# A change to a kernel

A Trainium2 kernel in raw Bass. Each change is traced through the code before it is run; then its result is given, and at the end why.

## The inputs

From the reference program:

~~~python
kernel_name = 'mk_macaron_d1_jaxref_r8_d5aca3'
_drawn_inputs = setup_inputs
def setup_inputs(seed: int=0):
    np.random.seed(seed)
    _w = jnp.asarray
    def _L0_attn_setup():
        import jax, jax.numpy as jnp
        import numpy as np
        EMBED = 128
        HEADS = 16
        HDIM = EMBED // HEADS
        B, S = (4, 512)
        key = jax.random.key(seed)
        ks = jax.random.split(key, 11)
        scale = 1.0 / np.sqrt(EMBED)
        def lin(k):
            return jax.random.uniform(k, (EMBED, EMBED), jnp.float32, -scale, scale)
        def bias(k):
            return jax.random.uniform(k, (EMBED,), jnp.float32, -scale, scale)
        return {'x': jax.random.normal(ks[0], (B, S, EMBED), jnp.float32), 'Wq': lin(ks[1]), 'bq': bias(ks[2]), 'Wk': lin(ks[3]), 'bk': bias(ks[4]), 'Wv': lin(ks[5]), 'bv': bias(ks[6]), 'Wg': lin(ks[7]), 'bg': bias(ks[8]), 'Wo': lin(ks[9]), 'bo': bias(ks[10])}
    _L0_attn_in = _L0_attn_setup()
    def _L0_ffn_setup():
        import jax, jax.numpy as jnp
        import numpy as np
        B, T, D, F, E = (4, 256, 128, 512, 8)
        key = jax.random.key(seed)
        k = jax.random.split(key, 7)
        x = jax.random.normal(k[0], (B, T, D), dtype=jnp.float32)
        wr = jax.random.normal(k[1], (D,), dtype=jnp.float32)
        br = jnp.zeros((), dtype=jnp.float32)
        W1 = jax.random.normal(k[2], (E, D, F), dtype=jnp.float32) * 0.02
        b1 = jnp.zeros((E, F), dtype=jnp.float32)
        W2 = jax.random.normal(k[3], (E, F, D), dtype=jnp.float32) * 0.02
        b2 = jnp.zeros((E, D), dtype=jnp.float32)
        return {'x': x, 'wr': wr, 'br': br, 'W1': W1, 'b1': b1, 'W2': W2, 'b2': b2}
    _L0_ffn_in = _L0_ffn_setup()
    _d = {'L0_attn_x': _L0_attn_in['x'], 'L0_attn_Wq': _L0_attn_in['Wq'], 'L0_attn_bq': _L0_attn_in['bq'], 'L0_attn_Wk': _L0_attn_in['Wk'], 'L0_attn_bk': _L0_attn_in['bk'], 'L0_attn_Wv': _L0_attn_in['Wv'], 'L0_attn_bv': _L0_attn_in['bv'], 'L0_attn_Wg': _L0_attn_in['Wg'], 'L0_attn_bg': _L0_attn_in['bg'], 'L0_attn_Wo': _L0_attn_in['Wo'], 'L0_attn_bo': _L0_attn_in['bo'], 'L0_ffn_wr': _L0_ffn_in['wr'], 'L0_ffn_br': _L0_ffn_in['br'], 'L0_ffn_W1': _L0_ffn_in['W1'], 'L0_ffn_b1': _L0_ffn_in['b1'], 'L0_ffn_W2': _L0_ffn_in['W2'], 'L0_ffn_b2': _L0_ffn_in['b2']}
    _x0 = _d['L0_attn_x']
    _d['L0_attn_x'] = jax.random.normal(jax.random.fold_in(jax.random.key(seed), 1), (8, 256, 128), dtype=_x0.dtype)
    del _x0
    return _d
def setup_inputs(seed=0):
    import zlib
    import numpy as np
    out = dict(_drawn_inputs(seed))
    spreads = {'L0_ffn_b1': (0.0, 0.1), 'L0_ffn_b2': (0.0, 0.1)}
    factors = {'L0_attn_bq': 4.332, 'L0_attn_bk': 3.913, 'L0_attn_bo': 47.369, 'L0_ffn_W1': 2.799}
    for name, (base, spread) in spreads.items():
        noise = np.random.default_rng([zlib.crc32(name.encode()), seed]).standard_normal(out[name].shape)
        drawn = base * np.exp(spread * noise) if base else spread * noise
        out[name] = jnp.asarray(drawn.astype(out[name].dtype))
    for name, factor in factors.items():
        out[name] = (out[name] * factor).astype(out[name].dtype)
    return out
~~~

## The kernel

This version passes the check below. Parts that the changes do not touch are left out, as marked.

~~~python
from contextlib import ExitStack
from itertools import chain, islice, zip_longest
import numpy as np
import concourse.bass as bass
from concourse import mybir
FP32, FP16, BF16 = mybir.dt.float32, mybir.dt.float16, mybir.dt.bfloat16
I32, U32 = mybir.dt.int32, mybir.dt.uint32
ALU = mybir.AluOpType
ACT = mybir.ActivationFunctionType
AX = mybir.AxisListType
P = 128
B, S, D = 8, 256, 128
E, F = 8, 512
TOKENS = B * S
TT = TOKENS // P
FC = F // P
NX = TT - 1
NT = E + NX
HT = 8
PER_BATCH = S // P
PARTS = ((0, 0, TT), (1, 0, HT), (1, HT, TT - PER_BATCH), (1, TT - PER_BATCH, TT))
HEAD = 8
BIAS_PARTS = 3
EPS = 1e-5
GROUPS = 4
GT = TT // GROUPS
SHARED = 1
ID, ROW, WIDE = D, D + 4, D + 4 + D
WIDTH = (D, WIDE)
W1, B1, B2, W2, BLOCK = 0, F, F + FC, F + FC + D, 2 * F + FC + D
COPY = W2
STAGED = 2 * E * F // COPY
XIN = 15
FIRST_ROWS = 9
YB = 10
AHEAD = 2
FIRST_GROUPS = (2, 3)
SPLIT = 2
EARLY = 4
FIRST_GATHERS = 3
def build(nc, x_d, wq_d, bq_d, wk_d, bk_d, wv_d, bv_d, wg_d, bg_d, wo_d, bo_d,
          wr_d, br_d, w1_d, b1_d, w2_d, b2_d, out_d, sorted_d, y_d):
    ctx = ExitStack()
    with ctx:
        def sb(name, shape, dt=FP32):
            return ctx.enter_context(nc.sbuf_tensor(name, shape, dt))
        def ps(name, shape, dt=FP32):
            return ctx.enter_context(nc.psum_tensor(name, shape, dt))
        def sem(name):
            return ctx.enter_context(nc.semaphore(name))
        norm = sb("norm", [P, TT, D])
        yin = sb("yin", [P, TT, D])
        rows = sb("rows", [P, TT, WIDE])
        xres = rows[:, :, ROW:WIDE]
        stage = sb("stage", [P, 2 * E * F])
        spare = sb("spare", [P, 28 * S])
        copies = [stage[:, r * COPY:(r + 1) * COPY] for r in range(STAGED)] \
            + [spare[:, r * COPY:(r + 1) * COPY] for r in range(NX - STAGED)]
        blocks = sb("blocks", [P, E, BLOCK])
        w1, w2 = blocks[:, :, W1:W1 + F], blocks[:, :, W2:W2 + F]
        b1raw, b2raw = sb("b1raw", [E * FC, P]), sb("b2raw", [1, E * D])
        wa = sb("wa", [P, 4, D])
        wo, bgh = sb("wo", [P, D]), sb("bgh", [P, 1])
        bias_rows, bias_hi, bias_mid = sb("bias_rows", [BIAS_PARTS, 4, D]), sb("bias_hi", [BIAS_PARTS, 4, D], BF16), sb("bias_mid", [BIAS_PARTS, 4, D], BF16)
        bias_sel, bias_parts = sb("bias_sel", [BIAS_PARTS, 4, D]), sb("bias_parts", [P, 5, D], BF16)
        bias_out = bias_parts[:, 3:5, :].rearrange("p a n -> p (a n)")
        wr_row, wr_all, wrsum = sb("wr_row", [1, D + 1]), sb("wr_all", [P, D + 1]), sb("wrsum", [P, 1])
        wrb, brb = wr_all[:, 0:D], wr_all[:, D:D + 1]
        ident32 = sb("ident32", [P, P])
        before = sb("before", [P, P], BF16)
        ones16, ones32 = sb("ones16", [P, S], BF16), sb("ones32", [P, P])
        headmask = sb("headmask", [P, P])
        expert_no, first_slot = sb("expert_no", [P, E, TT]), sb("first_slot", [P, E, TT])
        extra_base = sb("extra_base", [P, E])
        extra_no = sb("extra_no", [P, NX, E])
        minus_half, minus_one = sb("minus_half", [P, TT]), sb("minus_one", [P, 1])
        empty_row = sb("empty_row", [P, WIDE])
        stats = [sb(f"stats{k}", [P, TT, 6]) for k in range(3)]
        mv = [sb(f"mv{k}", [P, TT, 2]) for k in range(3)]
        var, varh = [sb(f"var{k}", [P, TT]) for k in range(3)], [sb(f"varh{k}", [P, TT]) for k in range(3)]
        rs0, rsq = [sb(f"rs0{k}", [P, TT]) for k in range(3)], [sb(f"rsq{k}", [P, TT]) for k in range(3)]
        rstd, shift = [sb(f"rstd{k}", [P, TT]) for k in range(3)], [sb(f"shift{k}", [P, TT]) for k in range(3)]
        dots = sb("dots", [P, TT])
        key, rk, rki, rgt = sb("key", [P, TT]), sb("rk", [P, TT]), sb("rki", [P, TT], I32), sb("rgt", [P, TT])
        rfl, rex = sb("rfl", [P, TT], I32), sb("rex", [P, TT], I32)
        onehot = sb("onehot", [P, E * TT], BF16)
        tot, scan, pre, rank = sb("tot", [P, E * TT]), sb("scan", [P, E * TT]), sb("pre", [P, E * TT]), sb("rank", [P, E * TT])
        beyond, newer0, newer, slot0, slot1, slot2, slot3 = (
            sb(n, [P, E * TT]) for n in ("beyond", "newer0", "newer", "slot0", "slot1", "slot2", "slot3"))
        PER_PART = range(len(PARTS))
        cnt, extra_end, past = ([sb(f"{n}{p}", shape) for p in PER_PART]
                                for n, shape in (("cnt", [P, E]), ("extra_end", [P, E]), ("past", [P, NX, E])))
        extra = [sb(f"extra{p}", [P, E], I32) for p in PER_PART]
        start, end0, newer_from, adj, adj_base, te_sum, te_before = (
            [sb(f"{n}{p}", [P, w]) for p in PER_PART]
            for n, w in (("start", E), ("end0", E), ("newer_from", E), ("adj", E), ("adj_base", E), ("te_sum", NX), ("te_before", NX)))
        cnti, cnt_new, rank_base0, rank_base, first_new, added_end, start0 = (
            sb(n, [P, E], I32 if n == "cnti" else FP32)
            for n in ("cnti", "cnt_new", "rank_base0", "rank_base", "first_new", "added_end", "start_diff"))
        te_new = sb("te_new", [P, NX])
        older0, older = sb("older0", [P, E * TT]), sb("older", [P, E * TT])
        posf, pos, pos1 = sb("posf", [P, TT]), sb("pos", [P, TT], I32), sb("pos1", [P, TT], I32)
        tile_of, row_of = sb("tile_of", [P, TT], I32), sb("row_of", [P, TT])
        row_no, tile_no, token_no = sb("row_no", [P, P], FP16), sb("tile_no", [P, TT, NT]), sb("token_no", [P, TT])
        row_hot, tile_hot = sb("row_hot", [P, TT, P], FP16), sb("tile_hot", [P, TT, NT], FP16)
        source = sb("source", [P, NT], I32)
        past_sum = sb("past_sum", [P, NX, 6])
        te = sb("te", [P, 2, NX + 1], I32)
        xin = sb("xin", [P, XIN, WIDE])
        xt = sb("xt", [P, 3, P])
        hid = sb("hid", [P, 3, FC, P])
        ybuf = sb("ybuf", [P, YB, D])
        nt_sb = sb("nt_sb", [P, 2, S])
        pair = lambda k: spare[:, 2 * S * k:2 * S * (k + 1)].rearrange("p (b n) -> p b n", b=2)
        qe, qt, gt, gat = (pair(k) for k in range(4))
        ke, kk, vv = (pair(k).rearrange("p b (t n) -> p b t n", t=PER_BATCH) for k in (4, 5, 6))
        kvm = sb("kvm", [P, 2, P])
        bank = [ps(f"bank{i}", [P, 512]) for i in range(8)]
        xt_ps = [bank[i][:, 0:P] for i in (0, 1)]
        h_ps = [bank[i][:].rearrange("p (c n) -> p c n", c=FC) for i in (2, 3, 7)]
        y_ps = [bank[i][:, 0:D] for i in (4, 5)]
        r_ps = bank[6][:, 0:2 * E * TT].rearrange("p (a n) -> p a n", a=2)
        b1_ps = bank[7][:, 0:E * FC]
        wr_ps = bank[3][:, 0:D + 1]
        b2_ps = [bank[i][:] for i in (4, 5)]
        source_ps = bank[6][:, 2 * E * TT:2 * E * TT + NT]
        nt_ps = bank[0][:, 0:S]
        q_ps, g_ps = bank[1][:, 0:S], bank[7][:, 0:S]
        kv_ps = bank[2][:].rearrange("p (t a n) -> p t a n", t=PER_BATCH, a=2)
        kvh_ps = bank[3][:, 0:P]
        at_ps = bank[4][:, 0:S]
        o_ps = bank[5][:, 0:S].rearrange("p (t n) -> p t n", t=PER_BATCH)
        NORM1 = [(t, PER_BATCH) for t in range(0, TT, PER_BATCH)]
        NORM0 = [(0, t, GT) for t in range(0, TT, GT)]
        ROOTS = NORM0 + [(1, t, m) for t, m in NORM1] \
            + [(2, 0, HT), (2, HT, TT - PER_BATCH - HT), (2, TT - PER_BATCH, PER_BATCH)]
        FIRST1, FIRST2 = GROUPS, GROUPS + len(NORM1)
        RSTD1, RSTD2 = 1, 1 + len(NORM1)
        norm1_of = lambda t: next(g for g, (t0, m) in enumerate(NORM1) if t0 <= t < t0 + m)
        TURNS = B + 2
        HALF_BATCHES = HT // PER_BATCH
        HALF_TURN = HALF_BATCHES + 2
        x_in = [sem(f"x_in{i}") for i in range(GROUPS)]
        y_in = [sem(f"y_in{i}") for i in range(len(NORM1))]
        route_in, wr_spread, wr_ready, b1_in, b2_in, w_in, wa_in = sem("route_in"), sem("wr_spread"), sem("wr_ready"), sem("b1_in"), sem("b2_in"), [[sem(f"w{i}_in{k}") for k in range(n)] for i, n in ((1, E // 2), (2, E // 2))], sem("wa_in")
        empty_set, filled = sem("empty_set"), sem("filled")
        rows_out, source_done, source_ready = sem("rows_out"), sem("source_done"), sem("source_ready")
        row_hot_ready = sem("row_hot_ready")
        products_ready, dots_summed = sem("products_ready"), sem("dots_summed")
        consts_done, dve_step, pool_step = sem("consts_done"), sem("dve_step"), sem("pool_step")
        b1_turned, b2_spread, bias_ready, wa_ready = sem("b1_turned"), sem("b2_spread"), sem("bias_ready"), sem("wa_ready")
        var_ready, pow_ready, rstd_ready = sem("var_ready"), sem("pow_ready"), sem("rstd_ready")
        row_ready = sem("row_ready")
        dispatched = [sem(f"dispatched{p}") for p in range(len(PARTS))]
        onehot_ready, ranked, routed, extra_ready, te_ready = sem("onehot_ready"), sem("ranked"), sem("routed"), sem("extra_ready"), sem("te_ready")
        L = [{n: sem(f"f{f}_{n}") for n in ("xt_done", "xt_copied", "h_done", "act_relu", "dve_relu", "y_done", "y_evac", "y_added")}
             for f in range(2)]
        xin_ready = [[sem(f"xin{f}_ready{u}") for u in range(XIN)] for f in range(2)]
        block_ready = [sem(f"block_ready{x}") for x in range(NX)]
        stored = [[sem(f"f{f}_stored{u}") for u in range(YB)] for f in range(2)]
        x1_ready = sem("x1_ready")
        n2_ready, n2_second, nt_done, nt_copied = sem("n2_ready"), sem("n2_second"), sem("nt_done"), sem("nt_copied")
        q_done, g_done, kv_done = sem("q_done"), sem("g_done"), sem("kv_done")
        qe_ready, q_ready, g_ready = sem("qe_ready"), sem("q_ready"), sem("g_ready")
        kev_ready, k_ready = sem("kev_ready"), sem("k_ready")
        kvh_done, kvm_ready, at_done, gated_ready = sem("kvh_done"), sem("kvm_ready"), sem("at_done"), sem("gated_ready")
        o_done, x2_ready = sem("o_done"), sem("x2_ready")
        block = ctx.enter_context(nc.Block())
        x_v = x_d.rearrange("b (h p) d -> p (b h) d", p=P)
        out_v = out_d.rearrange("b (h p) d -> p (b h) d", p=P)
        group = lambda i: slice(GT * i, GT * i + GT)
        def tile_weights(t):
            return blocks[:, t] if t < E else copies[t - E]
        def load_experts(f, engine):
            return nc.values_load_multi_w_load_instructions(te[0:1, f, 0:NX], engines=[engine], min_val=0, max_val=E - 1,
                skip_runtime_bounds_check_because="VectorE cuts these numbers to E - 1 where it writes them, and they are counts")[1]
        on_act = lambda t: t % 2 == 0
        def moved(k, places):
            return 16 * (k // places + 1)
        @block.sync
        def _(sp):
            for i in range(GROUPS):
                sp.dma_start(xres[:, group(i), :], x_v[:, group(i), :]).then_inc(x_in[i], 16)
                if i == 0:
                    sp.dma_start(wr_row[0:1, 0:D], wr_d.rearrange("(a n) -> a n", a=1)).then_inc(route_in, 16)
                    sp.dma_start(wr_row[0:1, D:D + 1], br_d).then_inc(route_in, 16)
            def attention_loads():
                for i, w in enumerate((wq_d, wg_d, wk_d, wv_d)):
                    sp.dma_start(wa[:, i, :], w).then_inc(wa_in, 16)
                sp.dma_start(wo[:], wo_d).then_inc(wa_in, 16)
                sp.dma_start(bgh[:], bg_d.rearrange("(n a) -> n a", a=1)).then_inc(wa_in, 16)
                for i, b in enumerate((bq_d, bk_d, bv_d, bo_d)):
                    sp.dma_start(bias_rows[:, i, :], b.rearrange("(a n) -> a n", a=1).to_broadcast([BIAS_PARTS, D])).then_inc(wa_in, 16)
            def weights(expert, x):
                sp.dma_start(copies[x], blocks[:, bass.ds(expert[x], 1), 0:COPY].rearrange("p a w -> p (a w)")
                             ).then_inc(block_ready[x], 16)
            def rows_in(t):
                if t >= XIN:
                    sp.wait_ge(L[1]["xt_done"], t - XIN + 1)
                    sp.wait_ge(stored[1][(t - XIN) % YB], moved(t - XIN, YB))
                sp.dma_start(xin[:, t % XIN, 0:WIDE], sorted_d[1][t * P:(t + 1) * P, :]).then_inc(xin_ready[1][t % XIN], 16)
# ... lines 202 to 225 left out
            sp.dma_start(sorted_d[1].rearrange("(p k) w -> p k w", p=P),
                         empty_row[:].rearrange("p (a w) -> p a w", a=1).to_broadcast([P, NT, WIDE])).then_inc(filled, 16)
            sp.wait_ge(routed, len(PARTS) + 1)
            expert = load_experts(1, mybir.EngineType.SP)
            for p, (f, t0, t1) in enumerate(PARTS):
                if f == 1:
                    sp.wait_ge(dispatched[p], 16 * (t1 - t0))
            for t in range(FIRST_ROWS):
                rows_in(t)
# ... lines 235 to 244 left out
        def _(pool):
            n = [0]
            G = nc.gpsimd
            def step(ins):
                n[0] += 1
                ins.then_inc(pool_step, 1)
                pool.wait_ge(pool_step, n[0])
            step(G.memset(empty_row[:], 0.0))
            G.memset(empty_row[:].bitcast(I32)[:, ID:ID + 1], TOKENS).then_inc(empty_set, 1)
            G.memset(minus_half[:], -0.5)
# ... lines 255 to 259 left out
            G.memset(bias_parts[:], 0.0)
            step(G.memset(headmask[:], 1.0))
            G.iota(rows[:].bitcast(I32)[:, :, ID:ID + 1], pattern=[[P, TT]], base=0, channel_multiplier=1)
            small = dict(channel_multiplier=0, allow_small_or_imprecise_dtypes=True)
# ... lines 264 to 274 left out
            hm = headmask[:].rearrange("p (g n) -> p g n", n=HEAD)
            step(G.affine_select(out=hm, in_=hm, compare_op=ALU.is_ge, fill=0.0, base=0,
                                 pattern=[[-HEAD, P // HEAD], [0, HEAD]], channel_multiplier=1))
            G.affine_select(out=hm, in_=hm, compare_op=ALU.is_ge, fill=0.0, base=HEAD - 1,
                            pattern=[[HEAD, P // HEAD], [0, HEAD]], channel_multiplier=-1).then_inc(consts_done, 1)
            def root(k):
                ln, t, m = ROOTS[k]
                pool.wait_ge(var_ready, k + 1)
                G.tensor_tensor(rs0[ln][:, t:t + m], var[ln][:, t:t + m], minus_half[:, t:t + m], ALU.pow
                                ).then_inc(pow_ready, 1)
            def gather_rows(t):
                if t >= XIN:
                    pool.wait_ge(L[0]["xt_done"], t - XIN + 1)
                G.indirect_dma_start(
                    xin[:, t % XIN, 0:D], None, y_d,
                    bass.IndirectOffsetOnAxis(ap=source[:, t:t + 1].bitcast(U32), axis=0)).then_inc(xin_ready[0][t % XIN], 16)
            def gather_y(j):
                G.indirect_dma_start(
                    yin[:, j, :], None, sorted_d[0],
                    bass.IndirectOffsetOnAxis(ap=pos[:, j:j + 1].bitcast(U32), axis=0)).then_inc(y_in[norm1_of(j)], 16)
            def dispatch(p, first=0, last=TT):
                f, t0, t1 = PARTS[p]
                pool.wait_ge(filled, 16)
                pool.wait_ge(routed, p + 1)
                for j in range(t0 + first, min(t0 + last, t1)):
                    pool.wait_ge(row_ready, B * f + j // PER_BATCH + 1)
                    G.indirect_dma_start(
                        sorted_d[f], bass.IndirectOffsetOnAxis(ap=pos1[:, j:j + 1].bitcast(U32), axis=0),
                        rows[:, j, :], None).then_inc(dispatched[p], 16)
            def collect(t):
                u = t % YB
                pool.wait_ge(L[1]["y_added"], t + 1)
                G.indirect_dma_start(
                    out_d.rearrange("b s d -> (b s) d"),
                    bass.IndirectOffsetOnAxis(ap=xin[:, t % XIN, ID:ID + 1].bitcast(U32), axis=0),
                    ybuf[:, u, :], None, bounds_check=TOKENS - 1, oob_is_err=False).then_inc(stored[1][u], 16)
            def products(g):
                pool.wait_ge(x_in[g], 16)
                pool.wait_ge(wr_ready, 1)
                G.tensor_tensor(norm[:, group(g), :], xres[:, group(g), :],
                                wrb.rearrange("p (a n) -> p a n", a=1).to_broadcast([P, GT, D]), ALU.mult
                                ).then_inc(products_ready, 1)
# ... lines 317 to 320 left out
            pool.wait_ge(extra_ready, 1)
            step(G.tensor_tensor(past[0][:], extra_no[:],
                                 extra_end[0][:].rearrange("p (a e) -> p a e", a=1).to_broadcast([P, NX, E]), ALU.subtract))
            step(G.tensor_scalar(past[0][:], past[0][:], 0.0, None, ALU.is_ge))
            step(G.tensor_tensor(past_sum[:, :, 0:4], past[0][:, :, 0:4], past[0][:, :, 4:8], ALU.add))
            step(G.tensor_tensor(past_sum[:, :, 4:6], past_sum[:, :, 0:2], past_sum[:, :, 2:4], ALU.add))
            step(G.tensor_tensor(te_sum[0][:], past_sum[:, :, 4], past_sum[:, :, 5], ALU.add))
            G.tensor_scalar(te[:, 0, 0:NX], te_sum[0][:], float(E - 1), None, ALU.min).then_inc(te_ready, 1)
            pool.wait_ge(source_ready, 1)
# ... lines 330 to 350 left out
        def _(act):
            A = nc.scalar
            def rows_normal(f, b):
                for j in range(PER_BATCH * b, PER_BATCH * (b + 1)):
                    ins = A.activation(rows[:, j, 0:D], xres[:, j, :], ACT.Identity, bias=shift[2 * f][:, j:j + 1],
                                       scale=rstd[2 * f][:, j:j + 1])
                ins.then_inc(row_ready, 1)
            def rows_to_memory(g):
                act.wait_ge(row_ready, (g + 1) * GT // PER_BATCH)
                act.dma_start(y_d.rearrange("(t p) d -> p t d", p=P)[:, group(g), :], rows[:, group(g), 0:D]).then_inc(rows_out, 16)
# ... lines 361 to 365 left out
            for b in range(B):
                rows_normal(0, b)
                if b % 2 == 0 and b > 0:
                    rows_to_memory(b // 2 - 1)
            rows_to_memory(GROUPS - 1)
            def ffn(f):
                s = L[f]
                def copy_turned(t):
                    act.wait_ge(s["xt_done"], t + 1)
                    if t >= 3:
                        act.wait_ge(s["h_done"], t - 2)
                    A.activation(xt[:, t % 3], xt_ps[t % 2], ACT.Copy).then_inc(s["xt_copied"], 1)
                def hidden(t):
                    w = tile_weights(t)
                    act.wait_ge(s["h_done"], t + 1)
                    if t >= 3:
                        act.wait_ge(s["y_done"], t - 2)
                    for c in range(FC):
                        ins = A.activation(hid[:, t % 3, c, :], h_ps[t % 3][:, c, :], ACT.Relu, bias=w[:, B1 + c:B1 + c + 1])
                    ins.then_inc(s["act_relu"], 1)
                if f == 0:
                    act.wait_ge(bias_ready, 1)
                copy_turned(0)
                for t in range(AHEAD):
                    copy_turned(t + 1)
                    if on_act(t):
                        hidden(t)
                for t in range(NT):
                    if t + AHEAD + 1 < NT:
                        copy_turned(t + AHEAD + 1)
                    if t + AHEAD < NT and on_act(t + AHEAD):
                        hidden(t + AHEAD)
            def attention_rows(b):
                act.wait_ge(rstd_ready, RSTD1 + 1 + norm1_of(PER_BATCH * b))
                for j in range(PER_BATCH * b, PER_BATCH * b + (1 if b < SPLIT else PER_BATCH)):
                    ins = A.activation(norm[:, j, :], xres[:, j, :], ACT.Identity, bias=shift[1][:, j:j + 1],
                                       scale=rstd[1][:, j:j + 1])
                ins.then_inc(n2_ready, 1)
            def copy_batch(b):
                act.wait_ge(nt_done, b + 1)
                if b >= 2:
                    act.wait_ge(kv_done, b - 1)
                    act.wait_ge(g_done, b - 1)
                A.activation(nt_sb[:, b % 2], nt_ps, ACT.Copy).then_inc(nt_copied, 1)
            ffn(0)
            attention_rows(0)
            copy_batch(0)
            for i in range(TURNS):
                k = i % 2
                if i < B:
# ... lines 416 to 433 left out
                if 1 <= i < B - 1:
                    copy_batch(i + 1)
                if i == HALF_TURN + 1:
                    act.wait_ge(rstd_ready, RSTD2 + 1)
                    rows_normal(1, 0)
                if i == HALF_TURN + 2:
                    for b in range(1, HALF_BATCHES):
                        rows_normal(1, b)
            for p, t0, t1 in ((p, t0, t1) for p, (f, t0, t1) in enumerate(PARTS) if p >= 2):
                act.wait_ge(rstd_ready, RSTD2 + p)
                for b in range(t0 // PER_BATCH, t1 // PER_BATCH):
# ... lines 445 to 447 left out
        def _(pe):
            MM, T = nc.tensor.matmul, nc.tensor.transpose
            def fill_wide(n):
                for _ in range(n):
                    MM(bank[3][:].rearrange("p (a n) -> p a n", a=4), ident32[:],
                       ident32[:].rearrange("p (a n) -> p a n", a=1).to_broadcast([P, 4, P]), start=True, stop=True)
            def rank_tokens(p):
                pe.wait_ge(onehot_ready, p + 1)
                n = E * (PARTS[p][2] - PARTS[p][1])
                MM(r_ps[:, 1, 0:n], ones16[:, 0:P], onehot[:, 0:n], start=True, stop=True)
                MM(r_ps[:, 0, 0:n], before[:], onehot[:, 0:n], start=True, stop=True).then_inc(ranked, 1)
            def find_sources():
                for j in range(TT):
                    pe.wait_ge(row_hot_ready, j + 1)
                    ins = MM(source_ps, row_hot[:, j, :], tile_hot[:, j, :], start=(j == 0), stop=(j == TT - 1))
                ins.then_inc(source_done, 1)
            def extra_experts(f):
                pe.wait_ge(te_ready, 1) if f == 0 else pe.wait_ge(routed, len(PARTS) + 1)
                return load_experts(f, mybir.EngineType.PE)
            def ffn(f, expert):
                s = L[f]
                def second_weights(t, c):
                    v = slice(W2 + c * D, W2 + (c + 1) * D)
                    if t < E:
                        return blocks[:, t, v]
                    return blocks[:, bass.ds(expert[t - E], 1), v].rearrange("p a n -> p (a n)")
                def turn(t):
                    pe.wait_ge(xin_ready[f][t % XIN], moved(t, XIN))
                    if t >= 2:
                        pe.wait_ge(s["xt_copied"], t - 1)
                    T(xt_ps[t % 2], xin[:, t % XIN, 0:D], ident32[:]).then_inc(s["xt_done"], 1)
                def hidden_ready(t):
                    pe.wait_ge(s["act_relu" if on_act(t) else "dve_relu"], t // 2 + 1)
                def first(t, c0=0, c1=FC):
                    w = tile_weights(t)
                    pe.wait_ge(s["xt_copied"], t + 1)
                    if t >= 3:
                        hidden_ready(t - 3)
                    if t < E:
                        if f == 0:
                            pe.wait_ge(w_in[0][t // 2], 16)
                    else:
                        x = t - E
                        pe.wait_ge(block_ready[x], 16 * (f + 1))
                    for c in range(c0, c1):
                        ins = MM(h_ps[t % 3][:, c, :], w[:, W1 + c * P:W1 + (c + 1) * P], xt[:, t % 3], start=True, stop=True)
                    if c1 == FC:
                        ins.then_inc(s["h_done"], 1)
                def second(t):
                    if f == 0 and t < E:
                        pe.wait_ge(w_in[1][t // 2], 32)
                    hidden_ready(t)
                    if t >= 2:
                        pe.wait_ge(s["y_evac"], t - 1)
                    for c in range(FC):
                        ins = MM(y_ps[t % 2], hid[:, t % 3, c, :], second_weights(t, c),
                                 start=(c == 0), stop=(c == FC - 1))
                    ins.then_inc(s["y_done"], 1)
                turn(0)
                for t in range(AHEAD):
                    if f == 0:
                        first(t, 0, FC // 2)
                        turn(t + 1)
                        first(t, FC // 2, FC)
                    else:
                        turn(t + 1)
                        first(t)
                for t in range(NT):
                    if t + AHEAD + 1 < NT:
                        turn(t + AHEAD + 1)
                    if t + AHEAD < NT:
                        first(t + AHEAD)
                    second(t)
# ... lines 521 to 535 left out
            def turn_batch(b):
                pe.wait_ge(n2_ready, b + 1)
                if b >= 1:
                    pe.wait_ge(nt_copied, b)
                for j in range(PER_BATCH):
                    if b < SPLIT and j == 1:
                        pe.wait_ge(n2_second, b + 1)
                    ins = T(nt_ps[:, j * P:(j + 1) * P], norm[:, PER_BATCH * b + j, :], ident32[:])
                ins.then_inc(nt_done, 1)
            def project_q(b):
                if b >= 1:
                    pe.wait_ge(q_ready, b)
                MM(q_ps, bias_parts[:, 0, :], ones16[:], start=True, stop=False)
                pe.wait_ge(nt_copied, b + 1)
                MM(q_ps, wa[:, 0, :], nt_sb[:, b % 2], start=False, stop=True).then_inc(q_done, 1)
            def project_kv(b):
                if b >= 1:
                    pe.wait_ge(k_ready, b)
                for j in range(PER_BATCH):
                    kv = kv_ps[:, j].rearrange("p a n -> p (a n)")
                    MM(kv, ones16[:, 0:P], bias_parts[:, 1:3, :].rearrange("p a n -> p (a n)"), start=True, stop=False)
                    ins = MM(kv, nt_sb[:, b % 2, j * P:(j + 1) * P], wa[:, 2:4, :].rearrange("p a n -> p (a n)"),
                             start=False, stop=True)
                ins.then_inc(kv_done, 1)
            def project_g(b):
                if b >= 1:
                    pe.wait_ge(g_ready, b)
                MM(g_ps, wa[:, 1, :], nt_sb[:, b % 2], start=True, stop=True).then_inc(g_done, 1)
            def keys_values(b):
                k = b % 2
                pe.wait_ge(k_ready, b + 1)
                if b >= 1:
                    pe.wait_ge(kvm_ready, b)
                for j in range(PER_BATCH):
                    ins = MM(kvh_ps, kk[:, k, j, :], vv[:, k, j, :], start=(j == 0), stop=(j == PER_BATCH - 1))
                ins.then_inc(kvh_done, 1)
            def attend(b):
                k = b % 2
                pe.wait_ge(kvm_ready, b + 1)
                pe.wait_ge(q_ready, b + 1)
                if b >= 1:
                    pe.wait_ge(gated_ready, b)
                MM(at_ps, kvm[:, k], qt[:, k], start=True, stop=True).then_inc(at_done, 1)
            def project_out(b):
                k = b % 2
                pe.wait_ge(gated_ready, b + 1)
                if b >= 1:
                    pe.wait_ge(x2_ready, b)
                MM(o_ps.rearrange("p t n -> p (t n)"), ones16[:, 0:P], bias_out[:], start=True, stop=False)
                for j in range(PER_BATCH):
                    ins = MM(o_ps[:, j, :], gat[:, k, j * P:(j + 1) * P], wo[:], start=False, stop=j == PER_BATCH - 1)
                ins.then_inc(o_done, 1)
            pe.wait_ge(y_in[0], 16 * NORM1[0][1])
            fill_wide(4)
            turn_batch(0)
            pe.wait_ge(wa_ready, 1)
            for i in range(TURNS):
                if i < B:
                    project_q(i)
                if 0 <= i - 1 < B:
                    keys_values(i - 1)
                if i < B:
                    project_kv(i)
                if 0 <= i - 2 < B:
                    project_out(i - 2)
                if i == HALF_TURN + 1:
                    rank_tokens(1)
                if i < B:
                    project_g(i)
                if i + 1 < B:
                    turn_batch(i + 1)
                if 0 <= i - 1 < B:
                    attend(i - 1)
            rank_tokens(2)
            rank_tokens(3)
            fill_wide(4)
            expert = extra_experts(1)
            pe.wait_ge(dispatched[2], 16 * (PARTS[2][2] - PARTS[2][1]))
            fill_wide(2)
            pe.wait_ge(dispatched[3], 16 * PER_BATCH)
            fill_wide(2)
            ffn(1, expert)
        @block.vector
        def _(dve):
            n = [0]
            V = nc.vector
            def step(ins):
                n[0] += 1
                ins.then_inc(dve_step, 1)
                dve.wait_ge(dve_step, n[0])
            def signal(ins):
                n[0] += 1
                ins.then_inc(dve_step, 1)
                return n[0]
            def tile_stats(ln, t, m):
                for j in range(t, t + m):
                    ins = V.bn_stats(stats[ln][:, j, :], xres[:, j, :])
                return ins
            def tile_dots(t, m):
                for j in range(t, t + m):
                    ins = V.tensor_tensor_reduce(out=norm[:, j, :], in0=xres[:, j, :], in1=wrb, scale=1.0,
                                                 scalar=0.0, op0=ALU.mult, op1=ALU.add, accum_out=dots[:, j:j + 1])
                return ins
            def aggregate(ln, t, m):
                for j in range(t, t + m):
                    ins = V.bn_aggr(mv[ln][:, j, :], stats[ln][:, j, :])
                return ins
            def add_eps(ln, t, m):
                V.tensor_scalar(var[ln][:, t:t + m], mv[ln][:, t:t + m, 1], EPS, None, ALU.add).then_inc(var_ready, 1)
                V.tensor_scalar(varh[ln][:, t:t + m], mv[ln][:, t:t + m, 1], EPS, -0.5, ALU.add, ALU.mult)
            def variance(ln, t, m):
                step(aggregate(ln, t, m))
                add_eps(ln, t, m)
            def inverse_root_levels(k, pieces=1):
                ln, t, _ = ROOTS[k]
                v = slice(t, t + sum(m for _, _, m in ROOTS[k:k + pieces]))
                dve.wait_ge(pow_ready, k + pieces)
                n = signal(V.tensor_tensor(rsq[ln][:, v], rs0[ln][:, v], rs0[ln][:, v], ALU.mult))
                yield
                dve.wait_ge(dve_step, n)
                n = signal(V.tensor_tensor(varh[ln][:, v], rsq[ln][:, v], varh[ln][:, v], ALU.mult))
                yield
                dve.wait_ge(dve_step, n)
                n = signal(V.scalar_tensor_tensor(rstd[ln][:, v], varh[ln][:, v], 1.5, rs0[ln][:, v], ALU.add, ALU.mult))
                yield
                dve.wait_ge(dve_step, n)
                V.scalar_tensor_tensor(shift[ln][:, v], mv[ln][:, v, 0], -1.0, rstd[ln][:, v], ALU.mult, ALU.mult
                                       ).then_inc(rstd_ready, 1)
                yield
            def inverse_root(k, pieces=1):
                for _ in inverse_root_levels(k, pieces):
                    pass
            def by_expert(a, p):
                m = PARTS[p][2] - PARTS[p][1]
                return a[:, 0:E * m].rearrange("p (e t) -> p e t", e=E)
            def spread(a, p):
                return a.rearrange("p (e o) -> p e o", o=1).to_broadcast([P, E, PARTS[p][2] - PARTS[p][1]])
            def raw_key(p):
                f, t0, t1 = PARTS[p]
                v = slice(t0, t1)
                return V.scalar_tensor_tensor(key[:, v], mv[2 * f][:, v, 0], wrsum[:, 0:1], dots[:, v], ALU.mult, ALU.subtract)
            def route_experts(p):
                f, t0, t1 = PARTS[p]
                v, m = slice(t0, t1), t1 - t0
                n = signal(V.tensor_tensor(rgt[:, v], key[:, v], rstd[2 * f][:, v], ALU.mult))
# ... lines 681 to 698 left out
            def route_first(p):
                f, t0, t1 = PARTS[p]
                n, m = E * (t1 - t0), t1 - t0
                dve.wait_ge(ranked, p + 1)
# ... lines 703 to 745 left out
            def extra_experts(p):
                step(V.tensor_tensor(past[p][:], extra_no[:],
                                     extra_end[p][:].rearrange("p (a e) -> p a e", a=1).to_broadcast([P, NX, E]), ALU.is_ge))
                signal(V.tensor_reduce(te_sum[p][:], past[p][:], AX.X, ALU.add))
# ... lines 750 to 763 left out
            def route_next(p):
                f, t0, t1 = PARTS[p]
                n, m, q = E * (t1 - t0), t1 - t0, p - 1
                dve.wait_ge(ranked, p + 1)
# ... lines 768 to 830 left out
                dve.wait_ge(dve_step, k)
                if p == len(PARTS) - 1:
                    V.tensor_scalar(te[:, f, 0:NX], te_sum[p][:], float(E - 1), None, ALU.min).then_inc(routed, 1)
                yield
            def run(levels):
                for _ in levels:
                    pass
            def first_half_routing():
                yield from inverse_root_levels(FIRST2)
                dve.wait_ge(rstd_ready, RSTD2 + 1)
                yield from route_experts(1)
                yield from route_first(1)
                yield from bases(1)
            def second_part_routing():
                yield from inverse_root_levels(FIRST2 + 1)
                dve.wait_ge(rstd_ready, RSTD2 + 2)
                yield from route_experts(2)
                yield from route_next(2)
                yield from bases(2)
            def slot_sources():
                dve.wait_ge(routed, 1)
                step(V.tensor_scalar(tile_of[:], pos[:], 7, None, ALU.logical_shift_right))
                V.scalar_tensor_tensor(row_of[:], tile_of[:], -float(P), posf[:], ALU.mult, ALU.add)
                step(V.tensor_tensor(tile_hot[:], tile_of[:].rearrange("p (t o) -> p t o", o=1).to_broadcast([P, TT, NT]),
                                     tile_no[:], ALU.is_equal))
                for j in range(TT):
# ... lines 857 to 860 left out
            def expert_biases():
                dve.wait_ge(b1_turned, 1)
                V.tensor_copy(blocks[:, :, B1:B1 + FC], b1_ps.rearrange("p (e c) -> p e c", e=E))
                dve.wait_ge(b2_spread, 1)
                for i in range(2):
                    half = slice(i * E // 2, (i + 1) * E // 2)
                    ins = V.tensor_scalar(blocks[:, half, B2:B2 + D], b2_ps[i].rearrange("p (e d) -> p e d", d=D), 0.5, None, ALU.mult)
                ins.then_inc(bias_ready, 1)
# ... lines 869 to 894 left out
            def input_levels(g):
                t, m = NORM1[g]
                dve.wait_ge(y_in[g], 16 * m)
                V.tensor_tensor(xres[:, t:t + m, :], xres[:, t:t + m, :], yin[:, t:t + m, :], ALU.add
                                ).then_inc(x1_ready, 1)
                yield
                dve.wait_ge(x1_ready, g + 1)
                n = signal(tile_stats(1, t, m))
                yield
                dve.wait_ge(dve_step, n)
                n = signal(aggregate(1, t, m))
                yield
                dve.wait_ge(dve_step, n)
                add_eps(1, t, m)
                yield
            def ffn(f):
                s = L[f]
                def hidden(t):
                    w = tile_weights(t)
                    dve.wait_ge(s["h_done"], t + 1)
                    if t >= 3:
                        dve.wait_ge(s["y_done"], t - 2)
                    for c in range(FC):
                        ins = V.tensor_scalar(hid[:, t % 3, c, :], h_ps[t % 3][:, c, :], w[:, B1 + c:B1 + c + 1], 0.0,
                                              ALU.add, ALU.max)
                    ins.then_inc(s["dve_relu"], 1)
                def output(t):
                    u = t % YB
                    dve.wait_ge(s["y_done"], t + 1)
                    if t >= YB:
                        dve.wait_ge(stored[f][u], moved(t - YB, YB))
                    V.scalar_tensor_tensor(ybuf[:, u, :], y_ps[t % 2], 0.5, tile_weights(t)[:, B2:B2 + D],
                                           ALU.mult, ALU.add).then_inc(s["y_evac"], 1)
                def add_x2(t):
                    dve.wait_ge(s["y_evac"], t + 1)
                    dve.wait_ge(xin_ready[f][t % XIN], moved(t, XIN))
                    V.tensor_tensor(ybuf[:, t % YB, :], ybuf[:, t % YB, :], xin[:, t % XIN, ROW:WIDE], ALU.add
                                    ).then_inc(s["y_added"], 1)
                for t in range(AHEAD):
                    if not on_act(t):
                        hidden(t)
                for t in range(NT):
                    if t >= 1:
                        output(t - 1)
                    if f == 1 and t >= NT - 4:
                        add_x2(t - 1)
                    if t + AHEAD < NT and not on_act(t + AHEAD):
                        hidden(t + AHEAD)
                    if f == 1 and 1 <= t < NT - 4:
                        add_x2(t - 1)
                    if f == 0 and t >= 12:
                        next(prepared, None)
                output(NT - 1)
                if f == 1:
                    add_x2(NT - 1)
            for i in range(GROUPS):
                dve.wait_ge(x_in[i], 16)
                step(tile_stats(0, GT * i, GT))
                variance(0, GT * i, GT)
                if i == 1:
                    dve.wait_ge(wr_spread, 1)
                    V.tensor_copy(wr_all[:], wr_ps).then_inc(wr_ready, 1)
            dve.wait_ge(wr_ready, 1)
            V.tensor_reduce(wrsum[:], wrb, AX.X, ALU.add)
            for i in range(GROUPS):
                if i != SHARED:
                    ins = tile_dots(GT * i, GT)
            step(ins)
            dve.wait_ge(dots_summed, 1)
            raw_key(0)
            inverse_root(0, GROUPS)
            dve.wait_ge(rstd_ready, 1)
            dve.wait_ge(consts_done, 1)
            run(route_experts(0))
            run(route_first(0))
            slot_sources()
            expert_biases()
            prepared = attention_weights()
            ffn(0)
            run(prepared)
            def second_row(b):
                j = PER_BATCH * b + 1
                dve.wait_ge(rstd_ready, RSTD1 + 1 + norm1_of(j))
                V.tensor_scalar(norm[:, j, :], xres[:, j, :], rstd[1][:, j:j + 1], shift[1][:, j:j + 1], ALU.mult, ALU.add
                                ).then_inc(n2_second, 1)
            run(input_levels(0))
            inverse_root(FIRST1)
            second_row(0)
            run(input_levels(1))
            inverse_root(FIRST1 + 1)
            second_row(1)
            def norm1_levels(g):
                root, sums = inverse_root_levels(FIRST1 + g), input_levels(g + 1) if g + 1 < B else ()
                for _ in chain(root, sums) if g in FIRST_GROUPS else zip_longest(root, sums):
                    yield
            SIDE = {i: norm1_levels(i + 2) for i in range(B - 2)}
            SIDE[0] = chain(input_levels(2), SIDE[0])
            SLOTS = {0: (2, 0, 0, 5, 9), 1: (2, 2, 2, 1, 1), HALF_TURN: (1, 1, 2, 3, 3), HALF_TURN + 1: (2, 0, 3, 4, 4), HALF_TURN + 2: (2, 3, 0, 0, 0),
                     TURNS - 1: (0, 0, 0, 0, 0)}
            side = iter(())
            def levels(k):
                for _ in range(k):
                    next(side, None)
            for i in range(TURNS):
                b, c, d = i - 1, i - 2, i - 3
                if 0 <= d < B - 2:
                    if d >= 1 and d != HALF_BATCHES:
                        dve.wait_ge(dve_step, stats_of)
                        aggregate(2, PER_BATCH * (d - 1), PER_BATCH)
                    dve.wait_ge(x2_ready, d + 1)
                    stats_of = signal(tile_stats(2, PER_BATCH * d, PER_BATCH))
                    ins = tile_dots(PER_BATCH * d, PER_BATCH)
                    if i == HALF_TURN:
                        dve.wait_ge(dve_step, stats_of)
                        step(aggregate(2, PER_BATCH * d, PER_BATCH))
                        add_eps(2, 0, HT)
                        raw_key(1)
                if i < B:
                    k = i % 2
                    dve.wait_ge(qe_ready, i + 1)
                    if i >= 2:
                        dve.wait_ge(at_done, i - 1)
                    V.scalar_tensor_tensor(qt[:, k], qe[:, k], 1.0, q_ps, ALU.min, ALU.max).then_inc(q_ready, 1)
                side = SIDE.get(i, side)
                slots = SLOTS.get(i, (1, 1, 1, 1, 1))
                levels(slots[0])
                if 0 <= b < B:
                    k = b % 2
                    dve.wait_ge(kvh_done, b + 1)
                    if b >= 2:
                        dve.wait_ge(at_done, b - 1)
                    V.tensor_tensor(kvm[:, k], kvh_ps, headmask[:], ALU.mult).then_inc(kvm_ready, 1)
                levels(slots[1])
                if 0 <= c < B:
                    v = slice(PER_BATCH * c, PER_BATCH * (c + 1))
                    dve.wait_ge(o_done, c + 1)
                    V.tensor_tensor(xres[:, v, :], o_ps, xres[:, v, :], ALU.add).then_inc(x2_ready, 1)
                if i == HALF_TURN:
                    side = first_half_routing()
                levels(slots[2])
                if i < B:
                    k = i % 2
                    dve.wait_ge(kev_ready, i + 1)
                    if i >= 2:
                        dve.wait_ge(kvh_done, i - 1)
                    V.scalar_tensor_tensor(kk[:, k], ke[:, k], 1.0, kv_ps[:, :, 0, :], ALU.min, ALU.max
                                           ).then_inc(k_ready, 1)
                levels(slots[3])
                if 0 <= b < B:
                    k = b % 2
                    dve.wait_ge(at_done, b + 1)
                    dve.wait_ge(g_ready, b + 1)
                    if b >= 2:
                        dve.wait_ge(o_done, b - 1)
                    V.scalar_tensor_tensor(gat[:, k], gt[:, k], 1.0, at_ps, ALU.add, ALU.mult).then_inc(gated_ready, 1)
                if i == TURNS - 2:
                    run(side)
                    dve.wait_ge(x2_ready, B - 1)
                    stats_of = signal(tile_stats(2, PER_BATCH * (d + 1), PER_BATCH))
                    tile_dots(PER_BATCH * (d + 1), PER_BATCH)
                    dve.wait_ge(dve_step, stats_of)
                    step(aggregate(2, PER_BATCH * d, 2 * PER_BATCH))
                    add_eps(2, HT, TT - PER_BATCH - HT)
                    raw_key(2)
                    side = second_part_routing()
                if i in SIDE:
                    run(side)
                levels(slots[4])
            dve.wait_ge(x2_ready, B)
            step(tile_stats(2, TT - PER_BATCH, PER_BATCH))
            variance(2, TT - PER_BATCH, PER_BATCH)
            dots_of = signal(tile_dots(TT - PER_BATCH, PER_BATCH))
            run(side)
            dve.wait_ge(dve_step, dots_of)
            raw_key(3)
            inverse_root(FIRST2 + 2)
            dve.wait_ge(rstd_ready, RSTD2 + 3)
            run(route_experts(3))
            run(route_next(3))
            ffn(1)
    return nc
_INS = ["L0_attn_x", "L0_attn_Wq", "L0_attn_bq", "L0_attn_Wk", "L0_attn_bk", "L0_attn_Wv", "L0_attn_bv",
        "L0_attn_Wg", "L0_attn_bg", "L0_attn_Wo", "L0_attn_bo", "L0_ffn_wr", "L0_ffn_br", "L0_ffn_W1",
        "L0_ffn_b1", "L0_ffn_W2", "L0_ffn_b2"]
def kernel(**inputs):
    import concourse.bacc as bacc
    from concourse.bass_utils import run_bass_kernel_spmd
    nc = bacc.Bacc("TRN2", target_bir_lowering=False, num_devices=1)
    arrays, args = {}, []
    for name in _INS:
        a = np.ascontiguousarray(inputs[name])
        if a.ndim == 0:
            a = a.reshape(1, 1)
        arrays[f"in_{name}"] = a
        args.append(nc.dram_tensor(f"in_{name}", a.shape, mybir.dt.from_np(a.dtype), kind="ExternalInput").ap())
    out = nc.dram_tensor("out", (B, S, D), FP32, kind="ExternalOutput").ap()
    sorted_rows = [nc.dram_tensor(f"sorted{f}", (NT * P, WIDTH[f]), FP32, kind="Internal").ap() for f in range(2)]
    y = nc.dram_tensor("y", (TOKENS, D), FP32, kind="Internal").ap()
    build(nc, *args, out, sorted_rows, y)
    r = run_bass_kernel_spmd(nc, [arrays], core_ids=[0])
    return r.results[0]["out"]
~~~

## The check

Each version is built for the chip and then run in the instruction-level simulator with its race detector on. The run must end, and the outputs must be finite and agree with the reference within bounds. A version can fail by a data race, a semaphore race, a deadlock, NaN or inf, wrong values, a read of memory that it has not written, or a refusal by the build. The simulator fills memory that was never written with NaN and refuses most reads of bytes that still belong to an earlier tile. The race detector takes semaphore waits and drains, with what follows from them, as order. Queue order serves between TensorE's matmuls and transposes, except in the row-tile case below; on another engine it does not order a compute instruction's write after an earlier compute instruction's read, whatever the distance. It also counts as data races, when nothing orders them, two engines on one PSUM bank and 32-partition quadrant, reads included; two matmuls from different row tiles of one tiling mode into one bank and quadrant; and two Pool instructions in which different Q7 cores both read or both write the same 16 partitions, the cores being counted from each operand's start partition. A wait on an engine's compute instruction covers its earlier compute instructions. Most reads of SBUF or PSUM bytes last written under another tensor's name are refused, padding included.

## Change 1, to the kernel above

~~~diff
--- before.py
+++ after.py
@@ -16,9 +16,9 @@
 FC = F // P
 NX = TT - 1
 NT = E + NX
-HT = 8
+HT, LT = 6, 12
 PER_BATCH = S // P
-PARTS = ((0, 0, TT), (1, 0, HT), (1, HT, TT - PER_BATCH), (1, TT - PER_BATCH, TT))
+PARTS = ((0, 0, TT), (1, 0, HT), (1, HT, LT), (1, LT, TT))
 HEAD = 8
 BIAS_PARTS = 3
 EPS = 1e-5
@@ -133,7 +133,7 @@
         NORM1 = [(t, PER_BATCH) for t in range(0, TT, PER_BATCH)]
         NORM0 = [(0, t, GT) for t in range(0, TT, GT)]
         ROOTS = NORM0 + [(1, t, m) for t, m in NORM1] \
-            + [(2, 0, HT), (2, HT, TT - PER_BATCH - HT), (2, TT - PER_BATCH, PER_BATCH)]
+            + [(2, 0, HT), (2, HT, LT - HT), (2, LT, TT - LT)]
         FIRST1, FIRST2 = GROUPS, GROUPS + len(NORM1)
         RSTD1, RSTD2 = 1, 1 + len(NORM1)
         norm1_of = lambda t: next(g for g, (t0, m) in enumerate(NORM1) if t0 <= t < t0 + m)
@@ -989,16 +989,16 @@
                     yield
             SIDE = {i: norm1_levels(i + 2) for i in range(B - 2)}
             SIDE[0] = chain(input_levels(2), SIDE[0])
-            SLOTS = {0: (2, 0, 0, 5, 9), 1: (2, 2, 2, 1, 1), HALF_TURN: (1, 1, 2, 3, 3), HALF_TURN + 1: (2, 0, 3, 4, 4), HALF_TURN + 2: (2, 3, 0, 0, 0),
-                     TURNS - 1: (0, 0, 0, 0, 0)}
+            SLOTS = {0: (2, 0, 0, 5, 9), 1: (2, 2, 2, 1, 1), HALF_TURN: (2, 1, 2, 3, 3), HALF_TURN + 1: (2, 0, 3, 4, 4),
+                     HALF_TURN + 2: (2, 3, 3, 3, 0), TURNS - 2: (0, 0, 0, 3, 4), TURNS - 1: (2, 2, 0, 0, 0)}
             side = iter(())
             def levels(k):
                 for _ in range(k):
                     next(side, None)
             for i in range(TURNS):
                 b, c, d = i - 1, i - 2, i - 3
-                if 0 <= d < B - 2:
-                    if d >= 1 and d != HALF_BATCHES:
+                if 0 <= d < B - 1:
+                    if d >= 1 and d not in (HALF_BATCHES, LT // PER_BATCH):
                         dve.wait_ge(dve_step, stats_of)
                         aggregate(2, PER_BATCH * (d - 1), PER_BATCH)
                     dve.wait_ge(x2_ready, d + 1)
@@ -1009,6 +1009,11 @@
                         step(aggregate(2, PER_BATCH * d, PER_BATCH))
                         add_eps(2, 0, HT)
                         raw_key(1)
+                    if i == TURNS - 2:
+                        dve.wait_ge(dve_step, stats_of)
+                        step(aggregate(2, PER_BATCH * d, PER_BATCH))
+                        add_eps(2, HT, LT - HT)
+                        raw_key(2)
                 if i < B:
                     k = i % 2
                     dve.wait_ge(qe_ready, i + 1)
@@ -1030,7 +1035,10 @@
                     dve.wait_ge(o_done, c + 1)
                     V.tensor_tensor(xres[:, v, :], o_ps, xres[:, v, :], ALU.add).then_inc(x2_ready, 1)
                 if i == HALF_TURN:
+                    run(side)
                     side = first_half_routing()
+                if i == TURNS - 2:
+                    side = second_part_routing()
                 levels(slots[2])
                 if i < B:
                     k = i % 2
@@ -1047,22 +1055,12 @@
                     if b >= 2:
                         dve.wait_ge(o_done, b - 1)
                     V.scalar_tensor_tensor(gat[:, k], gt[:, k], 1.0, at_ps, ALU.add, ALU.mult).then_inc(gated_ready, 1)
-                if i == TURNS - 2:
-                    run(side)
-                    dve.wait_ge(x2_ready, B - 1)
-                    stats_of = signal(tile_stats(2, PER_BATCH * (d + 1), PER_BATCH))
-                    tile_dots(PER_BATCH * (d + 1), PER_BATCH)
-                    dve.wait_ge(dve_step, stats_of)
-                    step(aggregate(2, PER_BATCH * d, 2 * PER_BATCH))
-                    add_eps(2, HT, TT - PER_BATCH - HT)
-                    raw_key(2)
-                    side = second_part_routing()
-                if i in SIDE:
+                if i in SIDE and i != HALF_TURN or i == HALF_TURN + 2:
                     run(side)
                 levels(slots[4])
             dve.wait_ge(x2_ready, B)
             step(tile_stats(2, TT - PER_BATCH, PER_BATCH))
-            variance(2, TT - PER_BATCH, PER_BATCH)
+            variance(2, LT, TT - LT)
             dots_of = signal(tile_dots(TT - PER_BATCH, PER_BATCH))
             run(side)
             dve.wait_ge(dve_step, dots_of)
~~~

### Trace

1. The diff, hunk by hunk.
 - Constants: `HT` goes from 8 to 6, `LT = 12` is new. `PARTS` becomes tiles 0..15, 0..5, 6..11, 12..15. It sets the lengths used by routing, rank matmuls (bank 6), `dispatched[p]`, and `HALF_BATCHES` = 3, `HALF_TURN` = 5.
 - `ROOTS`: the last three entries become (2,0,6), (2,6,6), (2,12,4), touching `var`, `varh`, `rs0`, `rstd`.
 - `SLOTS` and the loop head: new level counts; statistics run up to d = 6 and the deferred aggregate is skipped for d in (3, 6).
 - A new block at `i == TURNS - 2` aggregates, adds eps and computes `raw_key(2)`.
 - After the x2 add, `run(side)` is inserted at `HALF_TURN`, and `second_part_routing` is installed at turn 8.
 - The old turn-8 block is removed; the `run(side)` condition changes; the last `variance` covers tiles 12..15.

2. Statistics on VectorE, `d = i - 3`. i=3: stats and dots for tiles 0,1. i=4: waits `stats_of`, aggregates 0,1; stats for 2,3. i=5: aggregates 2,3; stats 4,5; then `step(aggregate(2, 4, 2))`, `add_eps(2, 0, 6)`, `raw_key(1)`. The wait in that step is on a later instruction than the dots of tiles 4,5, so it covers them and all of `mv[2]` 0..5. Every input of `raw_key(1)` is ordered.

3. Later turns. i=6: d=3 equals `HALF_BATCHES`, no aggregate; stats 6,7. i=7: aggregates 6,7; stats 8,9. i=8: aggregates 8,9; stats 10,11; step-aggregates 10,11; `add_eps(2, 6, 6)`, `raw_key(2)`. i=9: d=6 is skipped as `LT // PER_BATCH`; stats and dots 12,13. After the loop come `step(tile_stats(2, 14, 2))` and `variance(2, 12, 4)`. Each tile is aggregated exactly once, after a covering wait. At i=9, `x2_ready` must be 7; the add for c=6 ran at i=8 on the same queue, so that wait can be met.

4. Does the removed block take a needed wait with it? It held `dve.wait_ge(x2_ready, B - 1)`, for tiles 12,13. The loop head at i=9 now waits `x2_ready` 7 before those same stats. Its `run(side)` finished first-half routing; i=7, which is `HALF_TURN + 2`, now does that. The dots of 12,13 write `norm` for batch 6, which the PE transposed long before `x2_ready` reached 7.

5. Counts of `var_ready`. Norm 0 gives 4. `input_levels(7)` lies in `SIDE[4]`, run out at the end of i=4, giving 12. The i=5 `add_eps` makes 13, i=8 makes 14 and the tail 15. Pool's `root(k)` waits k+1, so k=12, 13, 14 find their own variances.

6. Could two `side` generators cross at i=5? `SIDE[5]` is the root of norm1 group 7, giving `rstd_ready` 9. Turn 5 is now `HALF_TURN` too, and would drop an unfinished generator. The inserted `run(side)` runs it out before `side = first_half_routing()`. That routing then brings `rstd_ready` to 10, the value `RSTD2 + 1` its own wait and ScalarE's i=6 wait ask for. The order of increments is kept.

7. Could rank and turn loops block each other? PE does `rank_tokens(1)` at i=6 after `project_out(4)`, needing `onehot_ready` 2. VectorE takes 2+3+3 levels of the routing in turn 5, then 2+0+3 and 4 in turn 6 before it waits `at_done` 6, which PE gives only after the rank. That is 17 levels, the same allowance relative to `HALF_TURN` as before, since the two turn entries after the switch are unchanged. The interior of `route_experts` and `route_first` is left out, but neither it nor this allowance changes. VectorE's earlier waits in turn 6 (`qe_ready`, `kvh_done`, `o_done`) need PE work issued before the rank. No cycle shows.

8. Second part. Turn 8 gives 3 levels, then the `gated_ready` add for batch 7, then 4 levels; turn 9 gives 2+2 before the x2 add of batch 7. If `route_next(2)` reaches `dve.wait_ge(ranked, 3)` there, PE must get through `project_out(7)`: it waits `gated_ready` 8 and `x2_ready` 7, both posted in turn 8. Then `rank_tokens(2)` needs `onehot_ready` 3, posted before the `ranked` wait. It closes without the batch 7 add. The bodies of `route_next` and `bases` are partly left out.

9. Rows. ScalarE normalises batch 0 at i=6, batches 1,2 at i=7, then for p=2 batches 3..5 after `rstd_ready` 11, for p=3 batches 6,7 after 12. `row_ready` climbs 9..16 in batch order, matching `B * f + j // PER_BATCH + 1` in `dispatch`.

10. Consumers of `dispatched[p]`. Pool runs `for j in range(t0 + first, min(t0 + last, t1))`, one indirect DMA per tile with `.then_inc(dispatched[p], 16)`. Totals: part 1 is 96, part 2 is 96, part 3 is now 4 × 16 = 64. SP waits `16 * (t1 - t0)`, so 64 for part 3, the full count. PE waits `dispatched[2]` at `16 * (PARTS[2][2] - PARTS[2][1])` = 96, full.
 The other PE wait is `pe.wait_ge(dispatched[3], 16 * PER_BATCH)` = 32. It was the full count when part 3 had two tiles, and the diff does not touch it.

11. Can 32 of 64 be met in only one way? The four scatters of tiles 12..15 are held apart only by `row_ready` 15 and 16, which concern ScalarE's rows, not completion of an earlier scatter. All four can be in flight. "DMA: Bandwidth & Descriptors" states that each DMA's semaphore rises by ones from engines that finish independently, and that with two DMAs in flight on one semaphore a partial count can be filled by the later DMA. Thus 32 may be made from tiles 12 and 13, or partly from 14 and 15. Nothing printed on Pool waits for `dispatched[3]` between them; Pool lines 330 to 350 are left out.

12. Does that early release damage data? PE's wait stands between two `fill_wide(2)` calls, and `ffn(1, expert)` is gated by `xin_ready[1]`, fed by SP loads issued after SP's full 64. The rows stay correct, so no data race or wrong value follows. The ambiguity of the wait itself remains.

13. Weighing. Statistics, keys, roots, levels and row handoffs close on printed waits. The one disagreement is the PE wait at 32 on a semaphore that four unordered DMAs raise to 64. Different increments can meet it, and that is a semaphore race whether or not the values suffer. The forecast is that the check stops there; the remaining doubt is whether unseen Pool lines separate the scatters.

Verdict before the run: it fails with a semaphore race (chance of passing: 10 in 100).

### Result

The version failed with a semaphore race.

~~~text
SemaphoreRace: PE (I-2421) waits for semaphore $148 dispatched3 >= 32, which can be met by Pool (I-738) (incremented it to 16), Pool (I-742) (incremented it to 32) and also by Pool (I-746) (incremented it to 48), Pool (I-750) (incremented it to 64): on hardware the wait may pass after either.
~~~

## Trying a fix

Step 10 found it: PE's wait of `16 * PER_BATCH` is the message's `dispatched3 >= 32`, while the four Pool scatters bring `dispatched[3]` to 16, 32, 48 and 64. The wait must take the full 64 from `PARTS`, as SP's does; no other printed `dispatched` wait has this slip.

~~~diff
--- before.py
+++ after.py
@@ -613,5 +613,5 @@
             pe.wait_ge(dispatched[2], 16 * (PARTS[2][2] - PARTS[2][1]))
             fill_wide(2)
-            pe.wait_ge(dispatched[3], 16 * PER_BATCH)
+            pe.wait_ge(dispatched[3], 16 * (PARTS[3][2] - PARTS[3][1]))
             fill_wide(2)
             ffn(1, expert)
~~~

At 64 every increment of `dispatched[3]` is needed, so no later scatter can stand in for an earlier one. SP already waits for the same 64 before the loads that feed `ffn(1, expert)`, so PE gains no dependency that its first transpose lacked. No space or count elsewhere changes. The remaining doubt is a second fault in the left-out routing or Pool lines, which the first message may have hidden. Chance of passing: 88 in 100.

The patched version passed the check.

The run confirms that a threshold of 64 removes the semaphore race, and no second fault showed in the simulator; the patched version was not run on a chip. The patch cures the fault. It gives up only that PE could start its last `fill_wide(2)` at half the count; the new tile split and level counts stay.

## Why change 1 failed

For DMAs that all raise one semaphore, the rule is that an increment which a wait does not count is safe only when it is ordered after the wait or after the increments counted; here the later scatters are ordered after neither. The check's message applies it, and the Trainium skill's DMA page gives the hardware ground. Before the change, part 3 was tiles 14 and 15, so 32 was the full count. On a chip the wait could pass early, but by the printed code no data depends on it.

The trace in hindsight. The forecast was right. Step 10 decided it with the counts, and step 11 gave the reason; step 12 rightly found no harmed data. Steps 7 and 8 rested partly on the left-out bodies of `route_experts`, `route_first`, `route_next` and `bases`, and step 11 left Pool lines 330 to 350 open. The message settles that last doubt: nothing there orders the later scatters after the earlier ones have landed. The patched version's pass with only the threshold changed shows that the left-out bodies on which steps 7 and 8 rested bring no deadlock in the simulator.

To carry over. When a change resizes a part whose DMAs all raise one semaphore, recount every wait on that semaphore on every engine, and look for thresholds written with another constant, such as `16 * PER_BATCH`, that equalled the full count only at the old size.
